# A change to a kernel

A Trainium2 kernel in raw Bass. Each change is traced through the code before it is run; then its result is given, and at the end why.

## The inputs

The reference program's inputs, by name, type and shape:

~~~text
x: float32 [32, 100, 128]
ctx_1024: float32 [32, 1444, 128]
mask_BxS_bf1: bool [32, 100]
L0_xattn_W_q: float32 [128, 128]
L0_xattn_W_k: float32 [128, 128]
L0_xattn_W_v: float32 [128, 128]
L0_xattn_W_o: float32 [128, 128]
L0_ffn_gate_w: float32 [128, 8]
L0_ffn_w1: float32 [8, 128, 512]
L0_ffn_w2: float32 [8, 512, 128]
~~~

## The kernel

This version passes the check below. Parts that the changes do not touch are left out, as marked.

~~~python
from contextlib import ExitStack
import math
import numpy as np
import concourse.bass as bass
from concourse import mybir
F32 = mybir.dt.float32
F32R = mybir.dt.float32r
U8 = mybir.dt.uint8
U32 = mybir.dt.uint32
I32 = mybir.dt.int32
ALU = mybir.AluOpType
ACT = mybir.ActivationFunctionType
AX = mybir.AxisListType
P = 128
HEADS = 16
EPS = 1e-5
CLIP = 50.0
TOP = 2
def xattn_moe(nc, x, ctx, mask, W_q, W_k, W_v, W_o, gate_w, w1, w2, out):
    B, SQ, D = x.shape
    SK = ctx.shape[1]
    E, _, F = w1.shape
    DH = D // HEADS
    TILES = -(-SK // P)
    FULL = SK // P
    TAIL = SK - FULL * P
    GROUPS = 4
    HG = HEADS // GROUPS
    GQ = HG * SQ
    PAIRS = HEADS // 2
    VW = 2 * DH + 1
    PQ = 2 * SQ
    CB = 3
    CHUNKS = TILES * GROUPS // CB
    RING = 8
    LAST_CHUNK = [(t * GROUPS + GROUPS - 1) // CB for t in range(TILES)]
    HALVES = 2 * TILES
    LAG = 2
    HALF_AT = [4 * (h // 6) + LAG + (2, 2, 2, 4, 4, 4)[h % 6] for h in range(HALVES)]
    KC = 4
    KSTEPS = TILES // KC
    KEY_COLS = [slice(k * KC * P, min((k + 1) * KC * P, SK)) for k in range(KSTEPS)]
    KEYS = [cols.stop - cols.start for cols in KEY_COLS]
    SCALE = 1.0 / math.sqrt(DH)
    LOW, HIGH = float(np.exp(np.float32(-CLIP))), float(np.exp(np.float32(CLIP)))
    KD = 16 * 4
    QD = 16 * HG
    QB = 4
    NQ = QB * SQ
    QSTEPS = B // QB
    DVE_NORMS = 4
    FC = F // P
    CAP = B * SQ
    ROW = D + 2
    TOKEN, HOME, WEIGHT = 0, D, D + 1
    NB = 8
    YCHUNKS = 8
    YB = B // YCHUNKS
    YPOOL = YB // 4
    NOWHERE = 1 << 20
    NT = (TOP * B * SQ + E * (P - 1)) // P
    assert (NT - 1) % NB == 0 and CAP % P == 0
    assert CHUNKS == 16 and TILES == 12 and B % 2 == 0 and D == P
    PREPARE = [("query", 0)]
    for k in range(KSTEPS):
        PREPARE += [("turn", k), ("key", k)]
    PREPARE += [("value", k) for k in range(KSTEPS)]
    FINISH = [("heads", 0), ("queries", 0), ("project", 0), ("tokens", 0), ("gate", 0), ("rank", 0)]
    STEPS = (PREPARE[1:7] + FINISH[:3] + PREPARE[:1] + PREPARE[7:8] + FINISH[3:5] + PREPARE[8:] + FINISH[5:])
    IN_LAST = [s in FINISH for s in STEPS]
    ALONE = PREPARE[7:9] + PREPARE[:1] + PREPARE[9:]
    FIRST_STEPS = [s if s in PREPARE else ("norm", QSTEPS - len(FINISH) + FINISH.index(s)) for s in STEPS]
    assert len(STEPS) == CHUNKS and QSTEPS - len(FINISH) == 2
    PROJECTED, GATED = STEPS.index(("project", 0)), STEPS.index(("gate", 0))
    def scratch_step(b, c):
        if isinstance(b, int) and b == B - 1:
            c = sum(IN_LAST[:c])
        return len(STEPS) * b + len(ALONE) + c
    def planned(b, c):
        if isinstance(b, int) and b == 0:
            return FIRST_STEPS[c]
        if isinstance(b, int) and b == B - 1 and not IN_LAST[c]:
            return None, 0
        return STEPS[c]
    def last_tile(c):
        return (c * CB + CB - 1) // GROUPS
    def later(b, least=1):
        return not isinstance(b, int) or b >= least
    def carry_wait(engine, told):
        engine.sem_inc(told, 1)
    es = ExitStack()
    with es:
        def sb(name, shape, dt=F32):
            return es.enter_context(nc.sbuf_tensor(name, shape, dt))
        def ps(name, shape):
            return es.enter_context(nc.psum_tensor(name, shape, F32))
        def sem(name):
            return es.enter_context(nc.semaphore(name))
        ident = sb("ident", [P, P])
        x_all = sb("x_all", [SQ, B, D])
        moments = sb("moments", [SQ, B, 2])
        rstd = sb("rstd", [SQ, B])
        half = sb("half", [SQ, B])
        mask_u8 = sb("mask_u8", [B, SQ], U8)
# ... lines 105 to 113 left out
        xT = xT_and_ctx[:, 0:B * SQ]
# ... lines 115 to 157 left out
        before = sb("before", [SQ, SQ])
# ... lines 159 to 164 left out
        stats = early[:, 0:B * 6].rearrange("q (b s) -> q b s", b=B)
        later_normed = early[:, B * 6:B * 6 + (QSTEPS - 2) * QB * D].rearrange("q (n j d) -> q n j d", j=QB, d=D)
        normed = [first_normed[:, r, :, :] for r in range(2)] + [later_normed[:, r, :, :] for r in range(QSTEPS - 2)]
        first_row = sb("first_row", [1, E])
        tile_i = sb("tile_i", [1, NT], I32)
# ... lines 170 to 184 left out
        tileT = ctxT[:, 2 * F:2 * F + 2 * P].rearrange("p (n r) -> p n r", n=2)
        hiddenT = k_full[:, 0:2, :].rearrange("p n (c r) -> p n c r", c=FC)
        y_all = [probs[0:SQ].rearrange("p r m q -> p (r m q)")[:, 0:B * D].rearrange("q (b d) -> q b d", b=B),
                 xT_and_ctx[0:SQ, 0:E * F].rearrange("q (b d) -> q b d", b=B)]
        expert_rows = nc.dram_tensor("expert_rows", [E * CAP + P, ROW], F32, kind="Internal").ap()
        outputs = nc.dram_tensor("expert_outputs", [TOP * B * SQ, D], F32, kind="Internal").ap()
        scores = ps("scores", [P, 2, CB, 512])
        o_sum = ps("o_sum", [P, 512])
        scratch = ps("scratch", [P, 512])
        x_loaded = [sem(f"x_loaded{h}") for h in range(2)]
        w_loaded = sem("w_loaded")
        mask_loaded = sem("mask_loaded")
        ctx_turned = sem("ctx_turned")
        ctxT_ready = sem("ctxT_ready")
        keys_projected = sem("keys_projected")
        mask_cast = sem("mask_cast")
        mask_in_psum = sem("mask_in_psum")
        mask_ready = sem("mask_ready")
        cleared = sem("cleared")
        ident_ready = sem("ident_ready")
        o_cleared = sem("o_cleared")
        stats_ready = sem("stats_ready")
        moments_ready = sem("moments_ready")
        var_ready = sem("var_ready")
        half_ready = sem("half_ready")
        rstd_ready = sem("rstd_ready")
        normed_ready = sem("normed_ready")
        w_in_psum = sem("w_in_psum")
        w_turned_ready = sem("w_turned_ready")
        xT_in_psum = sem("xT_in_psum")
        xT_ready = sem("xT_ready")
        wq_rep_ready = sem("wq_rep_ready")
        own_low_step = sem("own_low_step")
        minus_low_ready = sem("minus_low_ready")
        q_stack_cleared = sem("q_stack_cleared")
        q_hi_ready = sem("q_hi_ready")
        q_stacked = sem("q_stacked")
        ctx_loaded = [sem(f"ctx_loaded{p}") for p in range(2)]
        scratch_filled = sem("scratch_filled")
        scratch_emptied = sem("scratch_emptied")
        k_hi_ready = sem("k_hi_ready")
        k_split = sem("k_split")
        q_split = sem("q_split")
        k_stacked = [sem(f"k_stacked{k}") for k in range(KSTEPS)]
        scores_ready = sem("scores_ready")
        exp_ready = sem("exp_ready")
# ... lines 231 to 286 left out
        WQ, WK, WV, WO = range(4)
        def add_outputs(engine, arithmetic, start, stop, first_added, both_added):
            for c in range(YCHUNKS):
                cols = slice(c * YB + start, c * YB + stop)
                engine.wait_ge(y_loaded[c], 16 * TOP)
                arithmetic.tensor_tensor(x_all[:, cols, :], x_all[:, cols, :], y_all[0][:, cols, :], ALU.add
                                         ).then_inc(first_added, 1)
                engine.wait_ge(first_added, c + 1)
                arithmetic.tensor_tensor(x_all[:, cols, :], x_all[:, cols, :], y_all[1][:, cols, :], ALU.add
                                         ).then_inc(both_added, 1)
        block = es.enter_context(nc.Block())
        @block.sync
        def _(sp):
            def load_ctx(b, p):
                sp.dma_start(ctx_nat[p][:, 0:FULL, :],
                             ctx[b, 0:FULL * P, :].rearrange("(p t) d -> p t d", t=FULL)
                             ).then_inc(ctx_loaded[p], 16)
                sp.dma_start(ctx_nat[p][0:TAIL, FULL, :], ctx[b, FULL * P:SK, :]
                             ).then_inc(ctx_loaded[p], 16)
            for n, w in enumerate((W_q, W_k, W_v, W_o)):
                sp.dma_start(w_nat[:, n, :], w).then_inc(w_loaded, 16)
            load_ctx(0, 0)
            sp.dma_start(mask_u8[:], mask).then_inc(mask_loaded, 16)
            for h in range(2):
                part = slice(0, QB) if h == 0 else slice(QB, B)
                sp.dma_start(x_all[:, part, :], x[part].rearrange("b q d -> q b d")).then_inc(x_loaded[h], 16)
            load_ctx(1, 1)
            sp.dma_start(gate_sb[:], gate_w).then_inc(gate_loaded, 16)
            def fill_rows(b):
                if later(b):
                    sp.wait_ge(rows_filled, 16 * b)
                sp.dma_start(expert_rows[0:E * CAP, :].rearrange("(e r) c -> r e c", e=E)[bass.ds(b * SQ, SQ)],
                             fill[0:SQ, :].unsqueeze(1).broadcast_to([SQ, E, ROW])).then_inc(rows_filled, 16)
            def stack_keys(p, b):
                for k in range(KSTEPS):
                    sp.wait_ge(k_split, KSTEPS * b + k + 1)
                    cols = slice(k * KC * P, (k + 1) * KC * P)
                    for t, part in enumerate((k_hi, k_lo, k_hi, k_lo)):
                        sp.dma_start(k_stack[p][t:P:4, :, cols].bitcast(F32),
                                     part[:, cols].bitcast(F32)).then_inc(k_stacked[k], 16)
            def stack_queries(p):
                R = 4 * DH
                for h in range(HG):
                    sp.dma_start(q_stack[p][h * R:(h + 1) * R, h, :, :].bitcast(F32),
                                 q_parts[h * R:(h + 1) * R, :, :].bitcast(F32)).then_inc(q_stacked, 16)
            sp.wait_ge(cleared, 3)
            stack_keys(0, 0)
            sp.wait_ge(q_stack_cleared, 2)
            sp.wait_ge(q_split, 1)
            stack_queries(0)
            sp.wait_ge(fill_step, 2)
            sp.dma_start(expert_rows[E * CAP:E * CAP + P, :], fill[:]).then_inc(spare_rows_filled, 16)
            fill_rows(0)
            def during(b, p):
                if later(b):
                    sp.wait_ge(scores_ready, CHUNKS * b)
                    carry_wait(sp, sp_passed)
                if not (isinstance(b, int) and b + 2 >= B):
                    sp.wait_ge(scratch_filled, scratch_step(b, 0))
                    load_ctx(b + 2, p)
                fill_rows(b + 1)
                stack_keys(1 - p, b + 1)
                sp.wait_ge(q_split, b + 2)
                stack_queries(1 - p)
# ... lines 351 to 355 left out
            during(B - 2, 0)
            sp.wait_ge(scratch_filled, scratch_step(B - 2, STEPS.index(("query", 0))) + 1)
            sp.dma_start(w1_sb, w1.rearrange("e d f -> d e f")).then_inc(w_experts_loaded, 16)
            for e in range(E):
# ... lines 360 to 364 left out
            def load_tile(t, n):
                if not isinstance(t, int) or t >= NB:
                    sp.wait_ge(y_ready, t - NB + 1)
                row = sp.value_load(table[0:1, 1, bass.ds(t, 1)], min_val=0, max_val=E * CAP)
                sp.dma_start(tile_in[n], expert_rows[bass.ds(row, P), :]).then_inc(tile_loaded[n], 16)
# ... lines 370 to 383 left out
            for c in range(YCHUNKS):
                sp.wait_ge(out_ready, c + 1)
                sp.wait_ge(out_ready_pool, c + 1)
                sp.dma_start(out[c * YB:(c + 1) * YB].rearrange("b q d -> q b d"),
                             x_all[:, c * YB:(c + 1) * YB, :]).then_inc(out_stored, 16)
            sp.wait_ge(out_stored, 16 * YCHUNKS)
        @block.gpsimd
        def _(pool):
# ... lines 392 to 411 left out
            for p in range(2):
                nc.gpsimd.memset(q_stack[p][:].bitcast(F32), 0.0).then_inc(q_stack_cleared, 1)
            pool.wait_ge(half_ready, 1)
            def invert_deviations(r):
                part = slice(r * QB, (r + 1) * QB)
                pool.wait_ge(moments_ready, r + 1)
                nc.gpsimd.tensor_scalar(rstd[:, part], moments[:, part, 1], EPS, None, ALU.add).then_inc(var_ready, 1)
                pool.wait_ge(var_ready, r + 1)
                nc.gpsimd.tensor_tensor(rstd[:, part], rstd[:, part], half[:, part], ALU.pow).then_inc(rstd_ready, 1)
            for r in range(2):
                invert_deviations(r)
            nc.gpsimd.memset(fill[:], 0.0).then_inc(fill_step, 1)
            pool.wait_ge(fill_step, 1)
            nc.gpsimd.memset(fill[:, HOME:HOME + 1], float(NOWHERE)).then_inc(fill_step, 1)
            nc.gpsimd.memset(before[:], 1.0).then_inc(before_step, 1)
            pool.wait_ge(before_step, 1)
            nc.gpsimd.affine_select(out=before[:], in_=before[:], compare_op=ALU.is_ge, fill=0.0, base=-1,
                                    pattern=[[1, SQ]], channel_multiplier=-1).then_inc(before_step, 1)
            nc.gpsimd.memset(ones[:], 1.0).then_inc(rows_ones_ready, 1)
            nc.gpsimd.iota(expert_ids_i[:], pattern=[[1, E]], base=0, channel_multiplier=0).then_inc(ids_step, 1)
            nc.gpsimd.iota(base_i[:], pattern=[[CAP, E]], base=0, channel_multiplier=0).then_inc(ids_step, 1)
            nc.gpsimd.iota(home_i[:], pattern=[[B * SQ, TOP]], base=0, channel_multiplier=1).then_inc(ids_step, 1)
            nc.gpsimd.iota(tile_i[:], pattern=[[1, NT]], base=0, channel_multiplier=0).then_inc(ids_step, 1)
            for r in range(2, DVE_NORMS):
                invert_deviations(r)
            for r in range(DVE_NORMS, QSTEPS):
                invert_deviations(r)
                pool.wait_ge(rstd_ready, r + 1)
                for j in range(QB):
                    b = r * QB + j
                    nc.gpsimd.tensor_scalar(normed[r][:, j, :], x_all[:, b, :], moments[:, b, 0:1],
                                            rstd[:, b:b + 1], ALU.subtract, ALU.mult).then_inc(normed_ready, 1)
            def invert_deviation(f):
                pool.wait_ge(homes_next, f + 1)
                if later(f):
                    pool.wait_ge(rows_sent, 16 * TOP * f)
                carry_wait(pool, pool_passed)
                nc.gpsimd.tensor_copy(rows[:, :, HOME], home[:]).then_inc(homes_written, 1)
                pool.wait_ge(homes_written, f + 1)
                carry_wait(pool, pool_passed)
                nc.gpsimd.tensor_scalar(home[:], home[:], float(SQ), None, ALU.add).then_inc(homes_next, 1)
                pool.wait_ge(moments1_ready, f + 1)
                carry_wait(pool, pool_passed)
                nc.gpsimd.tensor_scalar(rstd1[:, 0:1], moments1[:, 1:2], EPS, None, ALU.add).then_inc(var1_ready, 1)
                pool.wait_ge(var1_ready, f + 1)
                nc.gpsimd.tensor_tensor(rstd1[:, 1:2], rstd1[:, 0:1], half[:, 0:1], ALU.pow).then_inc(rstd1_ready, 1)
            def route(f):
                pool.wait_ge(routes_ready, f + 1)
                pool.wait_ge(rows_filled, 16 * (f + 1))
                carry_wait(pool, pool_passed)
                for k in range(TOP):
                    nc.gpsimd.indirect_dma_start(
                        out=expert_rows[0:E * CAP, :], out_offset=bass.IndirectOffsetOnAxis(ap=row_atu[:, k:k + 1], axis=0),
                        in_=rows[:, k, :], in_offset=None).then_inc(rows_sent, 16)
            def during(b, p):
                if later(b):
                    invert_deviation(b - 1)
                if later(b):
                    route(b - 1)
# ... lines 471 to 479 left out
            def send(t, n):
                pool.wait_ge(y_ready, t + 1)
                carry_wait(pool, pool_passed)
                nc.gpsimd.indirect_dma_start(
                    out=outputs[:, :], out_offset=bass.IndirectOffsetOnAxis(ap=tile_home[n][:], axis=0),
                    in_=tile_out[n], in_offset=None, bounds_check=TOP * B * SQ - 1, oob_is_err=False
                ).then_inc(y_sent[n], 16)
# ... lines 487 to 492 left out
        def _(pe):
            def turn_ctx(into, p, k):
                for j in range(KC):
                    n = P if k * KC + j < FULL else TAIL
                    last = nc.tensor.transpose(into[:, j * P:j * P + n], ctx_nat[p][0:n, k * KC + j, :],
                                               ident[0:n, 0:n])
                return last
            def project_k(into, k):
                return nc.tensor.matmul(into[:, 0:KEYS[k]], w_turned[:, WK, :], ctxT[:, KEY_COLS[k]],
                                        start=True, stop=True)
            def project_q(b):
                cols = slice(b * SQ, (b + 1) * SQ) if isinstance(b, int) else bass.ds(b * SQ, SQ)
                for g in range(GROUPS):
                    last = nc.tensor.matmul(scratch[:, g * SQ:(g + 1) * SQ],
                                            wq_rep[:, g, :, :].rearrange("p r t -> p (r t)"),
                                            xT[:, cols], start=True, stop=True)
                return last
            def project_v(k):
                for j in range(KC):
                    t = k * KC + j
                    last = nc.tensor.matmul(scratch[:, j * P:(j + 1) * P], ctxT[:, t * P:(t + 1) * P],
                                            w_turned[:, WV, :], start=True, stop=True)
                return last
            def turn_tokens(into, r):
                pe.wait_ge(normed_ready, QB * (r + 1))
                for j in range(QB):
                    last = nc.tensor.transpose(into[:, j * SQ:(j + 1) * SQ], normed[r][:, j, :],
                                               ident[0:SQ, 0:SQ])
                return last
            def into_scratch(name, k, p, b, f, step):
                if not (isinstance(step, int) and step == 0):
                    pe.wait_ge(scratch_emptied, step)
                if name == "norm":
                    last = turn_tokens(scratch, k)
                elif name == "query":
                    last = project_q(b)
                elif name == "turn":
                    last = turn_ctx(scratch, p, k)
                elif name == "key":
                    last = project_k(scratch, k)
                elif name == "value":
                    last = project_v(k)
                elif name == "heads":
                    pe.wait_ge(o_taken, f + 1)
                    for n in range(4):
                        last = nc.tensor.transpose(scratch[0:SQ, n * P:(n + 1) * P],
                                                   o_raw[:, n * SQ:(n + 1) * SQ], ident[:])
                elif name == "queries":
                    last = nc.tensor.transpose(scratch[:, 0:SQ], attn[:], ident[0:SQ, 0:SQ])
                elif name == "project":
                    last = nc.tensor.matmul(scratch[0:SQ, 0:D], attnT[:], w_turned[:, WO, :],
                                            start=True, stop=True)
                elif name == "tokens":
                    pe.wait_ge(rows_ready, f + 1)
                    last = nc.tensor.transpose(scratch[:, 0:SQ], rows[:, 0, TOKEN:D], ident[0:SQ, 0:SQ])
                elif name == "gate":
                    if isinstance(f, int) and f == 0:
                        pe.wait_ge(gate_loaded, 16)
                    last = nc.tensor.matmul(scratch[0:SQ, 0:E], zT[:], gate_sb[:], start=True, stop=True)
                else:
                    pe.wait_ge(chosen_ready, f + 1)
                    if isinstance(f, int) and f == 0:
                        pe.wait_ge(before_step, 2)
                        pe.wait_ge(rows_ones_ready, 1)
                    nc.tensor.matmul(scratch[0:SQ, 0:E], before[:], chosen[:], start=True, stop=True)
                    last = nc.tensor.matmul(scratch[0:SQ, E:2 * E], ones[:], chosen[:], start=True, stop=True)
                last.then_inc(scratch_filled, 1)
            def score_chunk(p, c):
                for m in range(CB):
                    t, g = divmod(c * CB + m, GROUPS)
                    last = nc.tensor.matmul(scores[:, c % 2, m, 0:GQ],
                                            k_stack[p][:, g, t * P:(t + 1) * P],
                                            q_stack[p][:, :, g, :],
                                            start=True, stop=True)
                last.then_inc(scores_ready, 1)
            def weigh_values(p, h):
                t, s = divmod(h, 2)
                for g in range(GROUPS):
                    c, m = divmod(t * GROUPS + g, CB)
                    last = nc.tensor.matmul(o_sum[32 * g:32 * g + VW, s * PQ:(s + 1) * PQ],
                                            v_ones[p][:, t, 2 * g + s, :],
                                            probs[:, c % RING, m, s * PQ:(s + 1) * PQ],
                                            start=(t == 0 and s == 0), stop=(t == TILES - 1),
                                            skip_group_check=True)
                last.then_inc(pv_done, 1)
            pe.wait_ge(w_loaded, 64)
            pe.wait_ge(ident_ready, 2)
            for n in range(4):
                last = nc.tensor.transpose(scores[:, 1, 2, n * P:(n + 1) * P], w_nat[:, n, :], ident[:])
            last.then_inc(w_in_psum, 1)
            pe.wait_ge(ctx_loaded[0], 32)
            pe.wait_ge(cleared, 3)
            for k in range(KSTEPS):
                turn_ctx(scores[:, 0, k, :], 0, k).then_inc(ctx_turned, 1)
            pe.wait_ge(w_turned_ready, 1)
            for k in range(KSTEPS):
                pe.wait_ge(ctxT_ready, k + 1)
                project_k(scores[:, 1, k, :], k).then_inc(keys_projected, 1)
            pe.wait_ge(mask_cast, 1)
            nc.tensor.transpose(scores[0:SQ, 0, 2, 0:B], mask_rows[:], ident[0:B, 0:B]).then_inc(mask_in_psum, 1)
            for step, (name, k) in enumerate(ALONE):
                if name == "query":
                    for r in range(2):
                        turn_tokens(scores[:, 0, r, :], r).then_inc(xT_in_psum, 1)
                    pe.wait_ge(xT_ready, 1)
                    pe.wait_ge(wq_rep_ready, 1)
                into_scratch(name, k, 0, 0, None, step)
            pe.wait_ge(xT_ready, 2)
            pe.wait_ge(k_split, KSTEPS)
            pe.wait_ge(mask_ready, 1)
            pe.wait_ge(q_stacked, QD)
            pe.wait_ge(k_stacked[0], KD)
            score_chunk(0, 0)
            def attend(i, p, b, last_one):
                for c in range(CHUNKS):
                    if c + 1 < CHUNKS:
                        if later(b) or c >= 1:
                            pe.wait_ge(exp_ready, CHUNKS * b + c)
                        for k in range(1, KSTEPS):
                            if c + 1 == k * KC * GROUPS // CB:
                                pe.wait_ge(k_stacked[k], KD * (b + 1))
                        score_chunk(p, c + 1)
                    elif not last_one:
                        pe.wait_ge(q_stacked, QD * (b + 2))
                        pe.wait_ge(k_stacked[0], KD * (b + 2))
                        pe.wait_ge(exp_ready, CHUNKS * b + c)
                        score_chunk(1 - p, 0)
                    name, k = planned(b, c)
                    if name == "turn" and k == 0:
                        pe.wait_ge(ctx_loaded[1 - p], 32 * (i + 1 + p))
                    if name:
                        into_scratch(name, k, 1 - p, b + 1, b - 1, scratch_step(b, c))
                    for h in range(HALVES):
                        if HALF_AT[h] == c:
                            pe.wait_ge(probs_ready, CHUNKS * b + LAST_CHUNK[h // 2] + 1)
                            if h == 0 and later(b):
                                pe.wait_ge(o_taken, b)
                            elif h == 0:
                                pe.wait_ge(o_cleared, 1)
                                pe.wait_ge(cleared, 9)
                            weigh_values(p, h)
                        elif HALF_AT[h] == c + CHUNKS and later(b):
                            pe.wait_ge(probs_ready, CHUNKS * (b - 1) + LAST_CHUNK[h // 2] + 1)
                            weigh_values(1 - p, h)
# ... lines 637 to 652 left out
            def turn_tile(t, n, i):
                pe.wait_ge(tile_loaded[n], 16 * (i + 1))
                if not isinstance(t, int) or t >= 2:
                    pe.wait_ge(tileT_ready, t - 1)
                nc.tensor.transpose(scores[:, n % 2, 2, 0:P], tile_in[n][:, TOKEN:D], ident[:]
                                    ).then_inc(tile_turned, 1)
            def up(t, n):
                pe.wait_ge(tileT_ready, t + 1)
                pe.wait_ge(w1_ready, t + 1)
                if not isinstance(t, int) or t >= 2:
                    pe.wait_ge(hidden_ready, t - 1)
                for c in range(FC):
                    last = nc.tensor.matmul(scores[:, n % 2, 0, c * P:(c + 1) * P],
                                            w1_tile[:, n % 2, c * P:(c + 1) * P], tileT[:, n % 2, :],
                                            start=True, stop=True)
                last.then_inc(hidden_in_psum, 1)
            def down(t, n):
                expert = pe.value_load(table[0:1, 0, bass.ds(t, 1)], min_val=0, max_val=E - 1)
                pe.wait_ge(hidden_ready, t + 1)
                if not isinstance(t, int) or t >= 2:
                    pe.wait_ge(y_ready, t - 1)
                for c in range(FC):
                    last = nc.tensor.matmul(scores[:, n % 2, 1, 0:D], hiddenT[:, n % 2, c, :],
                                            w2_sb[:, bass.ds(expert, 1), c, :].rearrange("f o d -> f (o d)"),
                                            start=(c == 0), stop=(c == FC - 1))
                last.then_inc(y_in_psum, 1)
            turn_tile(0, 0, 0)
            def tile(t, n, i):
                if not (isinstance(t, int) and t == NT - 1):
                    turn_tile(t + 1, (n + 1) % NB, i + (n + 1) // NB)
                up(t, n)
                if not (isinstance(t, int) and t == 0):
                    down(t - 1, (n - 1) % NB)
# ... lines 686 to 693 left out
        def _(act):
            act.wait_ge(w_in_psum, 1)
            nc.scalar.copy(w_turned[:, WK, :].rearrange("p (h d g) -> p h d g", h=HG, d=DH),
                           scores[:, 1, 2, WK * P:(WK + 1) * P].rearrange("p (g h d) -> p h d g", g=GROUPS, h=HG))
# ... lines 698 to 700 left out
            for k in range(KSTEPS):
                act.wait_ge(ctx_turned, k + 1)
                nc.scalar.copy(ctxT[:, KEY_COLS[k]], scores[:, 0, k, 0:KEYS[k]]).then_inc(ctxT_ready, 1)
            act.wait_ge(w_turned_ready, 1)
            nc.scalar.copy(wq_rep[:], w_turned[:, WQ, :].rearrange("p (g r) -> p g r", g=GROUPS)
                           .unsqueeze(3).broadcast_to([P, GROUPS, HG * DH, 4])).then_inc(wq_rep_ready, 1)
            def take(name, k, b, f, step):
                if name not in ("norm", "turn", "key", "query", "queries", "tokens"):
                    return
                act.wait_ge(scratch_filled, step + 1)
                if name == "norm":
                    nc.scalar.copy(xT[:, k * NQ:(k + 1) * NQ], scratch[:, 0:NQ]).then_inc(scratch_emptied, 1)
                elif name == "turn":
                    nc.scalar.copy(ctxT[:, KEY_COLS[k]], scratch[:, 0:KEYS[k]]).then_inc(scratch_emptied, 1)
                elif name == "key":
                    if later(b):
                        act.wait_ge(k_split, KSTEPS * (b - 1) + k + 1)
                    nc.scalar.copy(k_full[:, k, 0:KEYS[k]], scratch[:, 0:KEYS[k]]).then_inc(scratch_emptied, 1)
                elif name == "query":
                    if later(b):
                        act.wait_ge(q_split, b)
                    nc.scalar.copy(q_full[:], scratch[:, 0:GROUPS * SQ]).then_inc(scratch_emptied, 1)
                elif name == "queries":
                    nc.scalar.copy(attnT[:], scratch[:, 0:SQ]).then_inc(scratch_emptied, 1)
                else:
                    nc.scalar.copy(zT[:], scratch[:, 0:SQ]).then_inc(scratch_emptied, 1)
            def second_share(f):
                act.wait_ge(gate_diff_ready, f + 1)
                nc.scalar.activation(gate_exp[:], gate_diff[:], ACT.Exp).then_inc(gate_exp_ready, 1)
            for step, (name, k) in enumerate(ALONE):
                if name == "query":
                    for r in range(2):
                        act.wait_ge(xT_in_psum, r + 1)
                        nc.scalar.copy(xT[:, r * NQ:(r + 1) * NQ], scores[:, 0, r, 0:NQ]).then_inc(xT_ready, 1)
                if name == "value":
                    act.wait_ge(scratch_filled, step + 1)
                    nc.scalar.copy(v_ones[0][:, k * KC:(k + 1) * KC, :, 0:2 * DH],
                                   scratch[:].rearrange("p (t n d) -> p t n d", t=KC, n=PAIRS)
                                   ).then_inc(scratch_emptied, 1)
                take(name, k, 0, None, step)
            def attend(b):
                for c in range(CHUNKS):
                    act.wait_ge(scores_ready, CHUNKS * b + c + 1)
                    if later(b) or c >= RING:
                        act.wait_ge(pv_done, HALVES * b + 2 * last_tile(c - RING) + 2)
                    nc.scalar.activation(probs[:, c % RING, :, :], scores[:, c % 2, :, 0:GQ], ACT.Exp,
                                         scale=SCALE).then_inc(exp_ready, 1)
                    name, k = planned(b, c)
                    take(name, k, b + 1, b - 1, scratch_step(b, c))
                    if c == GATED + 2 and later(b):
                        second_share(b - 1)
            attend(0)
            attend(1)
            with act.Fori(1, B // 2 - 1) as i:
                attend(2 * i)
                attend(2 * i + 1)
# ... lines 757 to 762 left out
            def take_tile(t, n):
                act.wait_ge(tile_turned, t + 1)
                if not isinstance(t, int) or t >= 2:
                    act.wait_ge(hidden_in_psum, t - 1)
                nc.scalar.copy(tileT[:, n % 2, :], scores[:, n % 2, 2, 0:P]).then_inc(tileT_ready, 1)
            def gelu(t, n):
                act.wait_ge(hidden_in_psum, t + 1)
                if not isinstance(t, int) or t >= 2:
                    act.wait_ge(y_in_psum, t - 1)
                nc.scalar.activation(hiddenT[:, n % 2, :, :], scores[:, n % 2, 0, :].rearrange("p (c r) -> p c r", c=FC),
                                     ACT.Gelu_apprx_tanh).then_inc(hidden_ready, 1)
            take_tile(0, 0)
            def tile(t, n):
                if not (isinstance(t, int) and t == NT - 1):
                    take_tile(t + 1, n + 1)
                gelu(t, n)
# ... lines 779 to 785 left out
        def _(dve):
            nc.vector.memset(o_sum[:], 0.0).then_inc(o_cleared, 1)
            def split_keys(b, k, step):
                cols = KEY_COLS[k]
                dve.wait_ge(scratch_emptied, step + 1)
                if later(b):
                    dve.wait_ge(k_stacked[k], KD * b)
                nc.vector.tensor_copy(k_hi[:, cols], k_full[:, k, 0:KEYS[k]]).then_inc(k_hi_ready, 1)
                dve.wait_ge(k_hi_ready, KSTEPS * b + k + 1)
                nc.vector.tensor_tensor(k_lo[:, cols], k_full[:, k, 0:KEYS[k]], k_hi[:, cols].bitcast(F32),
                                        ALU.subtract).then_inc(k_split, 1)
            def split_queries(b, step):
                dve.wait_ge(scratch_emptied, step + 1)
                if later(b):
                    dve.wait_ge(q_stacked, QD * b)
                flat = q_parts[:].rearrange("p g q -> p (g q)")
                nc.vector.tensor_copy(flat, q_full[:]).then_inc(q_hi_ready, 1)
                dve.wait_ge(q_hi_ready, b + 1)
                nc.vector.scalar_tensor_tensor(out=flat, in0=flat.bitcast(F32), scalar=minus_low[:], in1=q_full[:],
                                               op0=ALU.mult, op1=ALU.add).then_inc(q_split, 1)
            def split(name, k, b, step):
                if name == "key":
                    split_keys(b, k, step)
                if name == "query":
                    split_queries(b, step)
            def take_values(p, k, step):
                dve.wait_ge(scratch_filled, step + 1)
                nc.vector.tensor_copy(v_ones[p][:, k * KC:(k + 1) * KC, :, 0:2 * DH],
                                      scratch[:].rearrange("p (t n d) -> p t n d", t=KC, n=PAIRS)
                                      ).then_inc(scratch_emptied, 1)
            def first_keys(k):
                cols = KEY_COLS[k]
                dve.wait_ge(keys_projected, k + 1)
                nc.vector.tensor_copy(k_hi[:, cols], scores[:, 1, k, 0:KEYS[k]]).then_inc(k_hi_ready, 1)
                dve.wait_ge(k_hi_ready, k + 1)
                nc.vector.tensor_tensor(k_lo[:, cols], scores[:, 1, k, 0:KEYS[k]], k_hi[:, cols].bitcast(F32),
                                        ALU.subtract).then_inc(k_split, 1)
            def moments_of(r):
                if r < 2:
                    dve.wait_ge(x_loaded[r], 16)
                for b in range(r * QB, (r + 1) * QB):
                    ins = nc.vector.bn_stats(stats[:, b, :], x_all[:, b, :])
                ins.then_inc(stats_ready, 1)
                dve.wait_ge(stats_ready, r + 1)
                for b in range(r * QB, (r + 1) * QB):
                    ins = nc.vector.bn_aggr(moments[:, b, :], stats[:, b, :])
                ins.then_inc(moments_ready, 1)
            def first_norm(r):
                dve.wait_ge(rstd_ready, r + 1)
                for j in range(QB):
                    b = r * QB + j
                    nc.vector.tensor_scalar(normed[r][:, j, :], x_all[:, b, :], moments[:, b, 0:1],
                                            rstd[:, b:b + 1], ALU.subtract, ALU.mult).then_inc(normed_ready, 1)
            dve.wait_ge(mask_loaded, 16)
            nc.vector.tensor_copy(mask_rows[:], mask_u8[:]).then_inc(mask_cast, 1)
            dve.wait_ge(own_low_step, 3)
            nc.vector.tensor_reduce(minus_low[:], own_low[:].unsqueeze(1), AX.X, ALU.add
                                    ).then_inc(minus_low_ready, 1)
            dve.wait_ge(minus_low_ready, 1)
            moments_of(0)
            moments_of(1)
            for k in range(KSTEPS):
                first_keys(k)
            for r in range(2):
                first_norm(r)
            for r in range(2, QSTEPS):
                moments_of(r)
                if r == 3:
                    split_queries(0, ALONE.index(("query", 0)))
            for r in range(2, DVE_NORMS):
                first_norm(r)
            dve.wait_ge(mask_in_psum, 1)
            nc.vector.tensor_copy(mask_f[:], scores[0:SQ, 0, 2, 0:B]).then_inc(mask_ready, 1)
            dve.wait_ge(ids_step, 4)
            nc.vector.tensor_copy(expert_ids[:], expert_ids_i[:]).then_inc(ids_step, 1)
            nc.vector.tensor_copy(base[:], base_i[:]).then_inc(ids_step, 1)
            nc.vector.tensor_copy(first_row[:], base_i[0:1, :]).then_inc(ids_step, 1)
            nc.vector.tensor_copy(home[:], home_i[:]).then_inc(homes_next, 1)
            nc.vector.tensor_copy(tile_no[:], tile_i[:]).then_inc(ids_step, 1)
            dve.wait_ge(ids_step, 8)
            def clip(b, c):
                dve.wait_ge(exp_ready, CHUNKS * b + c + 1)
                chunk = probs[:, c % RING, :, :].rearrange("p m q -> p (m q)")
                nc.vector.tensor_scalar(chunk, chunk, LOW, HIGH, ALU.max, ALU.min).then_inc(probs_ready, 1)
            def take_sums(b):
                dve.wait_ge(pv_done, HALVES * (b + 1))
                nc.vector.tensor_copy(o_raw[:], o_sum[:, 0:GQ]).then_inc(o_taken, 1)
            def heads(f, step):
# ... lines 874 to 878 left out
                for h in range(2):
                    dst = attn[:].rearrange("q (g s h d) -> q s h g d", g=GROUPS, s=2, h=2)[:, :, h, :, :]
                    r = rden[:].rearrange("q (s h) g -> q s h g", s=2)[:, :, h, :]
                    ins = nc.vector.tensor_tensor(
                        dst, sums[:, :, h, :, h * DH:(h + 1) * DH],
                        r.unsqueeze(3).broadcast_to([SQ, 2, GROUPS, DH]), ALU.mult)
                ins.then_inc(scratch_emptied, 1)
            def tokens_of(f):
                return x_all[:, bass.ds(f, 1), :].rearrange("q o d -> q (o d)")
            def project(f, step):
                dve.wait_ge(scratch_filled, step + 1)
                if isinstance(f, int) and f == 0:
                    dve.wait_ge(mask_ready, 1)
                nc.vector.scalar_tensor_tensor(out=tokens_of(f), in0=scratch[0:SQ, 0:D],
                                               scalar=mask_f[:, bass.ds(f, 1)], in1=tokens_of(f),
                                               op0=ALU.mult, op1=ALU.add).then_inc(scratch_emptied, 1)
                dve.wait_ge(scratch_emptied, step + 1)
                carry_wait(dve, dve_passed)
# ... lines 897 to 900 left out
            def norm_tokens(f):
                dve.wait_ge(rstd1_ready, f + 1)
                if later(f):
                    dve.wait_ge(rows_sent, 16 * TOP * f)
                for k in range(TOP):
                    ins = nc.vector.tensor_scalar(rows[:, k, TOKEN:D], tokens_of(f), moments1[:, 0:1],
                                                  rstd1[:, 1:2], ALU.subtract, ALU.mult)
                ins.then_inc(rows_ready, 1)
            def best_two(f, step):
                dve.wait_ge(scratch_filled, step + 1)
                nc.vector.tensor_copy(logits[:], scratch[0:SQ, 0:E]).then_inc(scratch_emptied, 1)
                dve.wait_ge(scratch_emptied, step + 1)
                carry_wait(dve, dve_passed)
                nc.vector.max(top8[:], logits[:]).then_inc(top_ready, 1)
                dve.wait_ge(top_ready, f + 1)
                carry_wait(dve, dve_passed)
                nc.vector.max_index(top_at[:], top8[:], logits[:]).then_inc(top_at_ready, 1)
                nc.vector.tensor_tensor(gate_diff[:], top8[:, 1:2], top8[:, 0:1], ALU.subtract
                                        ).then_inc(gate_diff_ready, 1)
            def pick(f):
                dve.wait_ge(top_at_ready, f + 1)
                nc.vector.tensor_copy(top_atf[:], top_at[:, 0:TOP]).then_inc(top_atf_ready, 1)
                dve.wait_ge(top_atf_ready, f + 1)
                nc.vector.tensor_tensor(picks[:], expert_ids[:].unsqueeze(1).broadcast_to([SQ, TOP, E]),
                                        top_atf[:].unsqueeze(2).broadcast_to([SQ, TOP, E]), ALU.is_equal
                                        ).then_inc(picks_ready, 1)
                dve.wait_ge(picks_ready, f + 1)
                nc.vector.tensor_tensor(chosen[:], picks[:, 0, :], picks[:, 1, :], ALU.add).then_inc(chosen_ready, 1)
            def rank(f, step):
# ... lines 930 to 938 left out
                nc.vector.tensor_tensor(place_of[:], picks[:], place[:].unsqueeze(1).broadcast_to([SQ, TOP, E]),
                                        ALU.mult).then_inc(place_of_ready, 1)
                dve.wait_ge(weight_ready, f + 1)
                nc.vector.tensor_tensor(rows[:, 1, WEIGHT:WEIGHT + 1], rows[:, 0, WEIGHT:WEIGHT + 1], gate_exp[:],
                                        ALU.mult).then_inc(weights_ready, 1)
                dve.wait_ge(place_of_ready, f + 1)
                nc.vector.tensor_reduce(row_at[:], place_of[:], AX.X, ALU.add).then_inc(row_at_ready, 1)
                dve.wait_ge(row_at_ready, f + 1)
                nc.vector.tensor_copy(row_atu[:], row_at[:]).then_inc(routes_ready, 1)
            def finish(name, f, step):
                if name == "heads":
                    heads(f, step)
                if name == "project":
                    project(f, step)
                if name == "gate":
                    best_two(f, step)
                if name == "rank":
                    rank(f, step)
            def attend(p, b):
                for c in range(CHUNKS):
                    if c == HALF_AT[-1] + 1 - CHUNKS and later(b):
                        take_sums(b - 1)
                    if c >= 1:
                        clip(b, c - 1)
                    elif later(b):
                        clip(b - 1, CHUNKS - 1)
                    name, k = planned(b, c)
                    if later(b) and c == PROJECTED + 2:
                        norm_tokens(b - 1)
                    if name == "value":
                        take_values(1 - p, k, scratch_step(b, c))
                    if c:
                        split(*planned(b, c - 1), b + 1, scratch_step(b, c - 1))
                    finish(name, b - 1, scratch_step(b, c))
                    if later(b) and c == GATED + 1:
                        pick(b - 1)
            attend(0, 0)
# ... lines 976 to 990 left out
            def chain(ins):
                nonlocal step
                step += 1
                ins.then_inc(table_step, 1)
                dve.wait_ge(table_step, step)
# ... lines 996 to 1022 left out
            def place_w1(t, n):
                expert = dve.value_load(table[0:1, 0, bass.ds(t, 1)], min_val=0, max_val=E - 1)
                if not isinstance(t, int) or t >= 2:
                    dve.wait_ge(hidden_in_psum, t - 1)
                nc.vector.tensor_copy(w1_tile[:, n % 2, :], w1_sb[:, bass.ds(expert, 1), :].rearrange("p o f -> p (o f)")
                                      ).then_inc(w1_ready, 1)
            def take_home(t, n, i):
                dve.wait_ge(tile_loaded[n], 16 * (i + 1))
                if not isinstance(t, int) or t >= NB:
                    dve.wait_ge(y_sent[n], 16 * i)
                nc.vector.tensor_copy(tile_home[n][:], tile_in[n][:, HOME:HOME + 1]).then_inc(home_ready, 1)
            def weigh(t, n):
                dve.wait_ge(y_in_psum, t + 1)
                nc.vector.tensor_scalar(tile_out[n], scores[:, n % 2, 1, 0:D], tile_in[n][:, WEIGHT:WEIGHT + 1],
                                        None, ALU.mult).then_inc(y_ready, 1)
            place_w1(0, 0)
            def tile(t, n, i):
                if not (isinstance(t, int) and t == NT - 1):
                    place_w1(t + 1, n + 1)
                take_home(t, n, i)
                if not (isinstance(t, int) and t == 0):
                    weigh(t - 1, (n - 1) % NB)
# ... lines 1045 to 1052 left out
_INS = ['x', 'ctx_1024', 'mask_BxS_bf1', 'L0_xattn_W_q', 'L0_xattn_W_k', 'L0_xattn_W_v', 'L0_xattn_W_o',
        'L0_ffn_gate_w', 'L0_ffn_w1', 'L0_ffn_w2']
_OUTS = [((32, 100, 128), 'float32')]
def kernel(**inputs):
# ... lines 1057 to 1062 left out
    for name in _INS:
# ... lines 1064 to 1067 left out
        args.append(nc.dram_tensor(f"in_{name}_dram", a.shape, _mybir.dt.from_np(a.dtype), kind="ExternalInput").ap())
    for i, (shape, dtype) in enumerate(_OUTS):
        dt = _mybir.dt.from_np(_np.dtype(dtype))
        args.append(nc.dram_tensor(f"out_{i}_dram", shape, dt, kind="ExternalOutput").ap())
# ... lines 1072 to 1076 left out
~~~

## The check

Each version is built for the chip and then run in the instruction-level simulator with its race detector on. The run must end, and the outputs must be finite and agree with the reference within bounds. A version can fail by a data race, a semaphore race, a deadlock, NaN or inf, wrong values, a read of memory that it has not written, or a refusal by the build. The simulator fills memory that was never written with NaN and refuses most reads of bytes that still belong to an earlier tile.

## Change 1, to the kernel above

~~~diff
--- before.py
+++ after.py
@@ -48,7 +48,7 @@
     QB = 4
     NQ = QB * SQ
     QSTEPS = B // QB
-    DVE_NORMS = 4
+    DVE_NORMS = 5
     FC = F // P
     CAP = B * SQ
     ROW = D + 2
@@ -68,9 +68,11 @@
     FINISH = [("heads", 0), ("queries", 0), ("project", 0), ("tokens", 0), ("gate", 0), ("rank", 0)]
     STEPS = (PREPARE[1:7] + FINISH[:3] + PREPARE[:1] + PREPARE[7:8] + FINISH[3:5] + PREPARE[8:] + FINISH[5:])
     IN_LAST = [s in FINISH for s in STEPS]
-    ALONE = PREPARE[7:9] + PREPARE[:1] + PREPARE[9:]
+    ALONE = PREPARE[:1] + PREPARE[7:] + [("norm", 1)]
+    assert ALONE[0] == ("query", 0)
     FIRST_STEPS = [s if s in PREPARE else ("norm", QSTEPS - len(FINISH) + FINISH.index(s)) for s in STEPS]
     assert len(STEPS) == CHUNKS and QSTEPS - len(FINISH) == 2
+    MOMENTS_AT, NORMS_AT = (2, 3, 4, 5, 6, 8), (4, 5, 6)
     PROJECTED, GATED = STEPS.index(("project", 0)), STEPS.index(("gate", 0))
     def scratch_step(b, c):
         if isinstance(b, int) and b == B - 1:
@@ -191,7 +193,7 @@
         scores = ps("scores", [P, 2, CB, 512])
         o_sum = ps("o_sum", [P, 512])
         scratch = ps("scratch", [P, 512])
-        x_loaded = [sem(f"x_loaded{h}") for h in range(2)]
+        x_loaded = [sem(f"x_loaded{n}") for n in range(3)]
         w_loaded = sem("w_loaded")
         mask_loaded = sem("mask_loaded")
         ctx_turned = sem("ctx_turned")
@@ -303,13 +305,15 @@
                              ).then_inc(ctx_loaded[p], 16)
                 sp.dma_start(ctx_nat[p][0:TAIL, FULL, :], ctx[b, FULL * P:SK, :]
                              ).then_inc(ctx_loaded[p], 16)
+            def load_x(n):
+                part = (slice(0, QB), slice(QB, 2 * QB), slice(2 * QB, B))[n]
+                sp.dma_start(x_all[:, part, :], x[part].rearrange("b q d -> q b d")).then_inc(x_loaded[n], 16)
             for n, w in enumerate((W_q, W_k, W_v, W_o)):
                 sp.dma_start(w_nat[:, n, :], w).then_inc(w_loaded, 16)
             load_ctx(0, 0)
+            load_x(0)
             sp.dma_start(mask_u8[:], mask).then_inc(mask_loaded, 16)
-            for h in range(2):
-                part = slice(0, QB) if h == 0 else slice(QB, B)
-                sp.dma_start(x_all[:, part, :], x[part].rearrange("b q d -> q b d")).then_inc(x_loaded[h], 16)
+            load_x(1)
             load_ctx(1, 1)
             sp.dma_start(gate_sb[:], gate_w).then_inc(gate_loaded, 16)
             def fill_rows(b):
@@ -334,6 +338,7 @@
             sp.wait_ge(q_stack_cleared, 2)
             sp.wait_ge(q_split, 1)
             stack_queries(0)
+            load_x(2)
             sp.wait_ge(fill_step, 2)
             sp.dma_start(expert_rows[E * CAP:E * CAP + P, :], fill[:]).then_inc(spare_rows_filled, 16)
             fill_rows(0)
@@ -418,8 +423,7 @@
                 nc.gpsimd.tensor_scalar(rstd[:, part], moments[:, part, 1], EPS, None, ALU.add).then_inc(var_ready, 1)
                 pool.wait_ge(var_ready, r + 1)
                 nc.gpsimd.tensor_tensor(rstd[:, part], rstd[:, part], half[:, part], ALU.pow).then_inc(rstd_ready, 1)
-            for r in range(2):
-                invert_deviations(r)
+            invert_deviations(0)
             nc.gpsimd.memset(fill[:], 0.0).then_inc(fill_step, 1)
             pool.wait_ge(fill_step, 1)
             nc.gpsimd.memset(fill[:, HOME:HOME + 1], float(NOWHERE)).then_inc(fill_step, 1)
@@ -432,7 +436,7 @@
             nc.gpsimd.iota(base_i[:], pattern=[[CAP, E]], base=0, channel_multiplier=0).then_inc(ids_step, 1)
             nc.gpsimd.iota(home_i[:], pattern=[[B * SQ, TOP]], base=0, channel_multiplier=1).then_inc(ids_step, 1)
             nc.gpsimd.iota(tile_i[:], pattern=[[1, NT]], base=0, channel_multiplier=0).then_inc(ids_step, 1)
-            for r in range(2, DVE_NORMS):
+            for r in range(1, DVE_NORMS):
                 invert_deviations(r)
             for r in range(DVE_NORMS, QSTEPS):
                 invert_deviations(r)
@@ -591,18 +595,16 @@
             pe.wait_ge(mask_cast, 1)
             nc.tensor.transpose(scores[0:SQ, 0, 2, 0:B], mask_rows[:], ident[0:B, 0:B]).then_inc(mask_in_psum, 1)
             for step, (name, k) in enumerate(ALONE):
+                if name == "norm":
+                    pe.wait_ge(mask_ready, 1)
+                    pe.wait_ge(q_stacked, QD)
+                    pe.wait_ge(k_stacked[0], KD)
+                    score_chunk(0, 0)
                 if name == "query":
-                    for r in range(2):
-                        turn_tokens(scores[:, 0, r, :], r).then_inc(xT_in_psum, 1)
+                    turn_tokens(scores[:, 0, 0, :], 0).then_inc(xT_in_psum, 1)
                     pe.wait_ge(xT_ready, 1)
                     pe.wait_ge(wq_rep_ready, 1)
                 into_scratch(name, k, 0, 0, None, step)
-            pe.wait_ge(xT_ready, 2)
-            pe.wait_ge(k_split, KSTEPS)
-            pe.wait_ge(mask_ready, 1)
-            pe.wait_ge(q_stacked, QD)
-            pe.wait_ge(k_stacked[0], KD)
-            score_chunk(0, 0)
             def attend(i, p, b, last_one):
                 for c in range(CHUNKS):
                     if c + 1 < CHUNKS:
@@ -729,9 +731,8 @@
                 nc.scalar.activation(gate_exp[:], gate_diff[:], ACT.Exp).then_inc(gate_exp_ready, 1)
             for step, (name, k) in enumerate(ALONE):
                 if name == "query":
-                    for r in range(2):
-                        act.wait_ge(xT_in_psum, r + 1)
-                        nc.scalar.copy(xT[:, r * NQ:(r + 1) * NQ], scores[:, 0, r, 0:NQ]).then_inc(xT_ready, 1)
+                    act.wait_ge(xT_in_psum, 1)
+                    nc.scalar.copy(xT[:, 0:NQ], scores[:, 0, 0, 0:NQ]).then_inc(xT_ready, 1)
                 if name == "value":
                     act.wait_ge(scratch_filled, step + 1)
                     nc.scalar.copy(v_ones[0][:, k * KC:(k + 1) * KC, :, 0:2 * DH],
@@ -821,7 +822,7 @@
                 nc.vector.tensor_tensor(k_lo[:, cols], scores[:, 1, k, 0:KEYS[k]], k_hi[:, cols].bitcast(F32),
                                         ALU.subtract).then_inc(k_split, 1)
             def moments_of(r):
-                if r < 2:
+                if r < 3:
                     dve.wait_ge(x_loaded[r], 16)
                 for b in range(r * QB, (r + 1) * QB):
                     ins = nc.vector.bn_stats(stats[:, b, :], x_all[:, b, :])
@@ -843,19 +844,15 @@
                                     ).then_inc(minus_low_ready, 1)
             dve.wait_ge(minus_low_ready, 1)
             moments_of(0)
-            moments_of(1)
-            for k in range(KSTEPS):
+            first_norm(0)
+            first_keys(0)
+            split_queries(0, ALONE.index(("query", 0)))
+            for k in range(1, KSTEPS):
                 first_keys(k)
-            for r in range(2):
-                first_norm(r)
-            for r in range(2, QSTEPS):
-                moments_of(r)
-                if r == 3:
-                    split_queries(0, ALONE.index(("query", 0)))
-            for r in range(2, DVE_NORMS):
-                first_norm(r)
             dve.wait_ge(mask_in_psum, 1)
             nc.vector.tensor_copy(mask_f[:], scores[0:SQ, 0, 2, 0:B]).then_inc(mask_ready, 1)
+            moments_of(1)
+            first_norm(1)
             dve.wait_ge(ids_step, 4)
             nc.vector.tensor_copy(expert_ids[:], expert_ids_i[:]).then_inc(ids_step, 1)
             nc.vector.tensor_copy(base[:], base_i[:]).then_inc(ids_step, 1)
@@ -958,6 +955,10 @@
                 for c in range(CHUNKS):
                     if c == HALF_AT[-1] + 1 - CHUNKS and later(b):
                         take_sums(b - 1)
+                    if isinstance(b, int) and b == 0 and c in MOMENTS_AT:
+                        moments_of(2 + MOMENTS_AT.index(c))
+                    if isinstance(b, int) and b == 0 and c in NORMS_AT:
+                        first_norm(2 + NORMS_AT.index(c))
                     if c >= 1:
                         clip(b, c - 1)
                     elif later(b):
~~~

### Trace

1. Hunks in order.
 - `DVE_NORMS` goes 4 to 5: round 4 of `normed` moves from the GpSimd queue to the vector queue.
 - `ALONE` becomes query, value0, value1, value2, ("norm", 1), five entries instead of four. `MOMENTS_AT` and `NORMS_AT` are added.
 - `x_loaded` becomes three semaphores.
 - Sync: `load_x(0)`, mask, `load_x(1)`; `load_x(2)` after `stack_queries(0)`.
 - GpSimd: only round 0 is inverted early; rounds 1 to 4 follow the iotas.
 - PE: only round 0 goes through `scores[:, 0, 0, :]`; round 1 goes through `scratch`; `score_chunk(0, 0)` moves before it; the waits on `xT_ready` 2 and `k_split` go.
 - ACT: one early xT copy.
 - DVE: moments 2 to 7 and norms 2 to 4 move into `attend(0, 0)`; `mask_ready` now comes before `first_norm(1)`.

2. Step numbers of scratch. `len(ALONE)` = 5, so `scratch_step(0, 0)` = 5. PE fills query (0), value0 to value2 (1 to 3) and norm1 (4), each but step 0 behind `scratch_emptied >= step`. ACT empties all five: `take` for query and norm, the value branch for values. `split_queries(0, 0)` waits `scratch_emptied` 1, which only the q_full copy can supply, because value0 needs that 1 first. The counts match.

3. Does the start-up hang? DVE: `moments_of(0)` needs `x_loaded[0]`; `first_norm(0)` needs `rstd_ready` 1, which GpSimd gives after `moments_ready` 1; `first_keys(0)` needs `keys_projected` 1, which PE gives before it enters ALONE; `split_queries` needs the query, which needs `normed_ready` 4 and `xT_ready` 1. Each producer stands ahead of its consumer. PE at "norm" needs `mask_ready`, then `q_stacked` 64, then `normed_ready` 8. DVE reaches `first_norm(1)` without needing that PE step, and GpSimd reaches `invert_deviations(1)` with no wait on PE. `load_x(2)` needs only `q_split` 1 and earlier. No cycle shows. GpSimd lines 392 to 411 are left out.

4. Removed wait `k_split, KSTEPS`. Chunk 1 overwrites `scores[:, 1, 0..2]`, which `first_keys` reads. Is that read finished? `stack_queries(0)` is issued by sync after `stack_keys(0, 0)`, which waits `k_split` 1, 2 and 3. So `q_stacked` 64, awaited by PE before chunk 0, implies `k_split` 3. Banks of half 0: (0,0) was read by the xT copy, awaited through `xT_ready` 1; (0,1) through `ctxT_ready` 3; (0,2) through `mask_ready` 1. These PSUM banks are handed over in order.

5. Moved x. `moments_of(2)` waits `x_loaded[2]`, which covers batches 8 to 31; later rounds follow on DVE. GpSimd norms read x only after `moments_ready` of that round. `stats` and rounds 2 to 7 of `normed` are views of `early`, whose definition is left out (lines 159 to 164). Nothing printed overwrites it during batch 0, where PE reads `normed[7]` at c = 15 anyway.

6. Vector trips in `attend(0, 0)`. c = 2: moments 2. c = 3: moments 3. c = 4: moments 4, norm 2, clip 3. c = 5: moments 5, norm 3, clip 4. c = 6: moments 6, norm 4, clip 5. c = 8: moments 7. GpSimd: inversions 1 to 4, then inversion 5 on `moments_ready` 6, then four norms of round 5, each `.then_inc(normed_ready, 1)`. DVE's `first_norm` increments the same `normed_ready`.

7. Can `normed_ready` be met by the wrong increments? `turn_tokens` waits `QB * (r + 1)`. After norms 0 to 2 the count is 12. At c = 5, `moments_of(5)` precedes `first_norm(3)`, so GpSimd may invert round 5 and add its four increments while DVE still has norm 3 to do. Count 16 can then be 12 from DVE plus 4 from GpSimd, with `normed[3]` incomplete. Likewise 20 can be 16 plus 4 of round 5, with `normed[4]` unwritten, since norm 4 comes only at c = 6, behind clip 4 and moments 6. GpSimd never waits for norms 3 or 4.

8. Does another wait order PE behind norms 3 and 4? `FIRST_STEPS` puts norm 2 at c = 6, norm 3 at c = 7, norm 4 at c = 8. Norm 2 is safe: round 5 on GpSimd needs moments 5, issued behind norm 2 on DVE. For norm 3, PE's latest wait on DVE is the one at c = 6 for halves 4 and 5: `LAST_CHUNK[2] + 1` = 4, clip 3, in DVE trip 4. Norm 3 is in trip 5. At c = 7 no `HALF_AT` matches (the values are 4, 6, 8, 10, 12, 14, 16, 18, some repeated), and at c = 8 `into_scratch` comes before the halves. `exp_ready` and `scratch_emptied` are ACT's there; ACT's only links to DVE are `k_split` values up to 3, and its `pv_done` wait leads back to clips of early chunks. So nothing orders norm 3 before PE's wait for 16, or norm 4 before the wait for 20.

9. How the earlier text closed this. DVE ran norms 0 to 3 before `mask_ready`, and PE awaited `mask_ready` before chunk 0. So 16 increments were already certain when PE waited 12 or 16, and 20 and above came only from GpSimd, in order. The new `mask_ready` comes before norm 1, so this cover is gone for rounds 2 to 4. Norm 1 itself is safe: no GpSimd increment can precede moments 5. Distinct engines run unsynchronized except through semaphores, as the Trainium skill's architecture page states, so queue timing is no cover.

10. Overlap in practice. Round 5 on GpSimd starts once moments 5 is done and its two small inversion operations have run, while DVE has norm 3, clip 4, moments 6 and norm 4 to go. The two sets of increments are likely to interleave around 16 to 24, just when PE waits for 16 and 20.

11. Weighing. Start-up order, scratch counts and PSUM handover hold. The fault is `normed_ready`, shared by two engines with no order between norms 3 and 4 on DVE and round 5 on GpSimd, while PE waits on totals. The consequence could also be an unordered read of `normed[3]` or `normed[4]`, but the ambiguous wait is its source and is met first. The forecast is a semaphore race.

Verdict before the run: it fails with a semaphore race (chance of passing: 13 in 100).

### Result

The version failed with a semaphore race.

~~~text
SemaphoreRace: Pool (I-731) increments semaphore 119:normed_ready from 16 to 17 and is not ordered after PE (I-1164)'s wait for it >= 16, which can be met by DVE (I-4440) (incremented it to 13), DVE (I-4441) (incremented it to 14), DVE (I-4442) (incremented it to 15), DVE (I-4443) (incremented it to 16) and also by DVE (I-4440) (incremented it to 13), DVE (I-4441) (incremented it to 14), DVE (I-4442) (incremented it to 15) and this update: on hardware the wait may pass after either.
~~~

## Trying a fix

Step 7 found it. Pool (I-731), taking `normed_ready` from 16 to 17, is a round 5 increment; PE (I-1164) waits for 16; DVE (I-4440) to (I-4443) are norm 3. Pool's first increment must follow all 20 from DVE, which also covers the wait for 20.

~~~diff
--- before.py
+++ after.py
@@ -442,4 +442,5 @@
                 invert_deviations(r)
                 pool.wait_ge(rstd_ready, r + 1)
+                pool.wait_ge(normed_ready, QB * r)
                 for j in range(QB):
                     b = r * QB + j
~~~

In round 5 the new wait asks for 20, which only DVE's norms 0 to 4 can supply, so Pool's increments come after every one that PE counts up to 20. Later rounds wait for Pool's own. No cycle appears: norm 4 needs `rstd_ready` 5, incremented before round 5 starts. The remaining risk is a second fault hidden behind this one, perhaps in the left-out aliases of `early`, but none shows in the printed lines. Chance of passing: 85 in 100.

The patched version passed the check.

The pass confirms that, once Pool's increments follow DVE's 20, the check finds no race and no deadlock; the patched version was not run on a chip. The patch cures the fault and keeps the shared count. It gives up the overlap of Pool's round 5 norms with DVE's norms 3 and 4. Only the wait for 20 closes the fault; the waits for 24 and 28 in rounds 6 and 7 merely recount Pool's own increments.

## Why change 1 failed

An increment that a wait did not count is safe when it is ordered after the wait, or after the increments that the wait counted; the race message reports one ordered after neither. In the first kernel DVE ran norms 0 to 3 before `mask_ready`, which PE awaited before its later rounds.

A run on a chip could give wrong values: engines are ordered only by semaphores (the Trainium skill's architecture page), so PE could transpose `normed[3]` before its last batch is written. No run shows those wrong values.

The trace in hindsight. The forecast was right, and by the reported cause. Step 7 decided it, with step 8 ruling out other order.

Step 7 also has a false sentence: "GpSimd never waits for norms 3 or 4." `invert_deviations(6)` waits for `moments_ready` 7, issued on DVE behind norm 3, and round 7 waits for 8, issued behind norm 4. Round 5 waits for neither norm, which is enough for the fault; round 6 does not wait for norm 4.

Its example of 12 plus 4 is one mix; the message names 15 plus 1. The message says nothing of the wait for 20.

Steps 3 and 5 rested partly on left-out lines; the patched version's pass settles both for the simulator. Step 10's "likely to interleave" was a guess, which the message partly bears out: Pool's 17 comes after norm 3's 16 and before any increment of norm 4.

The other consequence named, an early read of `normed[3]` or `normed[4]`, was not reported in either run.

To carry over. When a change moves increments of a semaphore that two engines share, check for each waited total, unless the waiter's earlier waits already make it certain, that every increment it does not count is ordered after the wait, or after the increments that it counts.
